# A change to a kernel

A Trainium2 kernel in raw Bass. Each change is traced through the code before it is run; then its result is given, and at the end why.

## The inputs

From the reference program:

~~~python
kernel_name = 'mk_xattn_ffn_d4_seqx_r4_b090d6'
~~~

The reference program's inputs, by name, type and shape:

~~~text
x: float32 [2, 1024, 256]
ctx_1024: float32 [2, 77, 256]
fside_Bx16xSxS2_0: float32 [2, 16, 1024, 77]
mask_Bx1xS2_ik0: int32 [2, 1, 77]
mask_Bx1xSxS2_bf0: bool [2, 1, 1024, 77]
L0_xattn_Wq: float32 [1024, 256]
L0_xattn_bq: float32 [1024]
L0_xattn_Wk: float32 [1024, 256]
L0_xattn_bk: float32 [1024]
L0_xattn_Wv: float32 [1024, 256]
L0_xattn_bv: float32 [1024]
L0_xattn_Wo: float32 [256, 1024]
L0_xattn_bo: float32 [256]
L0_ffn_W_in: float32 [256, 1024]
L0_ffn_b_in: float32 [1024]
L0_ffn_W_out: float32 [1024, 256]
L0_ffn_b_out: float32 [256]
L1_xattn_Wq: float32 [256, 256]
L1_xattn_Wk: float32 [256, 256]
L1_xattn_Wv: float32 [256, 256]
L1_xattn_Wo: float32 [256, 256]
L1_xattn_W1: float32 [1024, 256]
L1_xattn_b1: float32 [1024]
L1_xattn_W2: float32 [256, 1024]
L1_xattn_b2: float32 [256]
L1_xattn_g1: float32 [256]
L1_xattn_be1: float32 [256]
L1_xattn_g2: float32 [256]
L1_xattn_be2: float32 [256]
L1_ffn_ln1_g: float32 [256]
L1_ffn_ln1_b: float32 [256]
L1_ffn_w_qkv: float32 [256, 768]
L1_ffn_b_qkv: float32 [768]
L1_ffn_w_o: float32 [256, 256]
L1_ffn_b_o: float32 [256]
L1_ffn_ln2_g: float32 [256]
L1_ffn_ln2_b: float32 [256]
L1_ffn_gate_w: float32 [256, 8]
L1_ffn_gate_b: float32 [8]
L1_ffn_W1: float32 [8, 256, 1024]
L1_ffn_b1: float32 [8, 1024]
L1_ffn_W2: float32 [8, 1024, 256]
L1_ffn_b2: float32 [8, 256]
L2_ffn_Wg: float32 [256, 8]
L2_ffn_bg: float32 [8]
L2_ffn_W1: float32 [8, 256, 1024]
L2_ffn_b1: float32 [8, 1024]
L2_ffn_W2: float32 [8, 1024, 256]
L2_ffn_b2: float32 [8, 256]
L3_xattn_wq: float32 [256, 256]
L3_xattn_bq: float32 [256]
L3_xattn_wk: float32 [256, 256]
L3_xattn_bk: float32 [256]
L3_xattn_wv: float32 [256, 256]
L3_xattn_bv: float32 [256]
L3_xattn_wo: float32 [256, 256]
L3_xattn_bo: float32 [256]
L3_ffn_Wr: float32 [256, 8]
L3_ffn_br: float32 [8]
L3_ffn_W1: float32 [8, 256, 1024]
L3_ffn_W2: float32 [8, 1024, 256]
~~~

## The kernel

This version passes the check below. Parts that the changes do not touch are left out, as marked.

~~~python
from contextlib import ExitStack, nullcontext
import concourse.bass as bass
from concourse import mybir
ALU = mybir.AluOpType
ACT = mybir.ActivationFunctionType
F32 = mybir.dt.float32
BF16 = mybir.dt.bfloat16
I32 = mybir.dt.int32
U8 = mybir.dt.uint8
AX = mybir.AxisListType.X
P = 128
BATCH, SEQ, D = 2, 1024, 256
TOK = BATCH * SEQ
NT = TOK // P
KD = D // P
# ... lines 16 to 18 left out
HEADS, DK = 16, 16
FF = 1024
FB = FF // P
EXPERTS = 8
CH = 512
NCH = TOK // CH
ROW = D + EXPERTS
PLACES = (EXPERTS * NT + 2) * P
RING = 4
EPS = 1e-5
# ... lines 29 to 32 left out
class Core:
    def __init__(self, nc, ctx, dram):
        self.nc, self.dram = nc, dram
        sb = lambda name, shape, dt=F32: ctx.enter_context(nc.sbuf_tensor(name, shape, dt))
        self.x = sb("x_resid", [P, NT, D])
        self.rows = sb("x_norm", [P, NT, ROW])
        self.xn = self.rows[:, :, 0:D]
        self.xnT = sb("x_normT", [P, KD, TOK])
        self.ctxT = sb("ctxT_sb", [P, KD, BATCH * KEYS])
        self.ident = sb("ident", [P, P])
        self.ps = ctx.enter_context(nc.psum_tensor("banks", [P, 8, CH], F32))
# ... lines 44 to 47 left out
    def semaphore(self, ctx, name):
# ... lines 49 to 56 left out
def bcast(ap, n):
    return ap.unsqueeze(0).broadcast_to([n] + list(ap.shape))
def load_inputs(core):
    nc, dram = core.nc, core.dram
    core.inputs_in = core.lasting_semaphore("inputs_in")
# ... lines 62 to 64 left out
class Loads:
    def __init__(self, core, ctx, name):
        self.core, self.ctx, self.name = core, ctx, name
        self.arrived, self.total = core.lasting_semaphore(f"{name}_in"), 0
        self.at = {}
    def place(self, n, shape, dt=F32):
# ... lines 71 to 74 left out
    def load(self, n, shape, source, dt=F32):
        self.at[n] = self.ctx.enter_context(self.core.nc.sbuf_tensor(f"{self.name}_{n}", shape, dt))
        self.core.nc.sync.dma_start(self.at[n][:], source).then_inc(self.arrived, 16)
        self.total += 16
    def wait(self, eng):
        eng.wait_ge(self.arrived, self.total)
    def __getitem__(self, n):
        return self.at[n]
def load_affine(core, ctx, name, gain, shift):
    loads = Loads(core, ctx, name)
    loads.load("gain", [P, KD], gain)
    loads.load("shift", [P, KD], shift)
    return loads
def layer_norm(core, name, src, dst, dstT=None, affineT=None, gain=None, shift=None, first=False, fetch=None):
    nc = core.nc
    with ExitStack() as ctx:
        sb = lambda n, shape, dt=F32: ctx.enter_context(nc.sbuf_tensor(f"{name}_{n}", shape, dt))
        sem = lambda n: core.semaphore(ctx, f"{name}_{n}")
        stats, moments = sb("stats", [P, NT, 6]), sb("moments", [P, NT, 2])
        std, rstd = sb("std", [P, NT]), sb("rstd", [P, NT])
        stats_done, moments_done, std_done, rstd_done = sem("stats"), sem("moments"), sem("std"), sem("rstd")
# ... lines 96 to 100 left out
            g_bc, s_bc = sb("gain", [P, D]), sb("shift", [P, D])
        block = core.stage(ctx)
        @block.sync
        def _(sp):
            if fetch is not None:
                fetch(sp)
            if gain is not None:
                sp.dma_start(g_bc[:], bcast(gain, P)).then_inc(gains_in, 16)
                sp.dma_start(s_bc[:], bcast(shift, P)).then_inc(gains_in, 16)
                sp.wait_ge(gains_in, 32)
# ... lines 111 to 147 left out
        def _(act):
            act.wait_ge(moments_done, NT + 1)
            act.activation(std[:], moments[:, :, 1], ACT.Sqrt).then_inc(std_done, 1)
            if dstT is not None:
                if affineT is not None:
                    affineT.wait(act)
                for g in range(NCH):
                    act.wait_ge(transposed, 2 * g + 1)
                    evacuate(act, True, g, 0).then_inc(evacuated, 1)
        if dstT is not None:
            @block.tensor
            def _(pe):
                for g in range(NCH):
                    pe.wait_ge(tile_normed, 4 * g + 4)
                    for k in range(KD):
                        for j in range(4):
                            mm = pe.transpose(core.ps[:, 2 * g + k, j * P:(j + 1) * P],
                                              dst[:, 4 * g + j, k * P:(k + 1) * P], core.ident[:])
                        mm.then_inc(transposed, 1)
# ... lines 167 to 171 left out
        block = core.stage(ctx)
        @block.tensor
        def _(pe):
            for g in range(NCH):
                for k in range(KD):
                    for j in range(4):
                        mm = pe.transpose(core.ps[:, 2 * g + k, j * P:(j + 1) * P],
                                          src[:, 4 * g + j, k * P:(k + 1) * P], core.ident[:])
                    mm.then_inc(transposed, 1)
        @block.vector
        def _(dve):
            for g in range(NCH):
                dve.wait_ge(transposed, 2 * g + 2)
                dve.tensor_copy(dstT[:, 1, g * CH:(g + 1) * CH], core.ps[:, 2 * g + 1, :]).then_inc(evacuated, 1)
        @block.scalar
        def _(act):
            for g in range(NCH):
                act.wait_ge(transposed, 2 * g + 1)
                act.copy(dstT[:, 0, g * CH:(g + 1) * CH], core.ps[:, 2 * g, :]).then_inc(evacuated, 1)
class QueryAttentionWeights:
    def __init__(self, core, ctx):
        self.dram = core.dram
# ... lines 194 to 203 left out
        dram = self.dram
# ... lines 205 to 214 left out
        self.dram = core.dram
        sb = lambda n, shape, dt=F32: ctx.enter_context(core.nc.sbuf_tensor(f"qw_{n}", shape, dt))
        self.loads = Loads(core, ctx, "q")
# ... lines 218 to 223 left out
        self.amax, self.scale, self.inv = sb("amax", [P, 2 * FB]), sb("scale", [P, 2 * FB]), sb("inv", [P, 2 * FB])
    def fetch(self, sp):
        dram = self.dram
# ... lines 227 to 230 left out
def query_softmax_attention(core, w, quant):
    nc, dram, ps = core.nc, core.dram, core.ps
    W = BATCH * KEYS
    SCALE = 64 ** -0.5
    with ExitStack() as ctx:
        sb = lambda n, shape, dt=F32: ctx.enter_context(nc.sbuf_tensor(f"a0_{n}", shape, dt))
        sem = lambda n: core.semaphore(ctx, f"a0_{n}")
# ... lines 238 to 247 left out
        s_mm, chain, bias_ready, exp_done, v_ready, y_mm, y_sb = (
            sem("s_mm"), sem("chain"), sem("bias"), sem("exp"), sem("v"), sem("y_mm"), sem("y_sb"))
        w_in_whole, wT_mm, wT_sb = sem("w_in_whole"), sem("wT_mm"), sem("wT_sb")
        block = core.stage(ctx)
# ... lines 252 to 325 left out
        def _(dve):
# ... lines 327 to 331 left out
            def weight_scales(i, wt):
                half = slice(i * FB, (i + 1) * FB)
# ... lines 334 to 372 left out
def quantised_ffn(core, quant):
    nc, dram, ps = core.nc, core.dram, core.ps
    x, xn, xnT = core.x, core.xn, core.xnT
    with ExitStack() as ctx:
        sb = lambda n, shape, dt=F32: ctx.enter_context(nc.sbuf_tensor(f"q_{n}", shape, dt))
        sem = lambda n: core.semaphore(ctx, f"q_{n}")
        stats, moments = sb("stats", [P, NT, 6]), sb("moments", [P, NT, 2])
        std, rstd = sb("std", [P, NT]), sb("rstd", [P, NT])
# ... lines 381 to 383 left out
        shifted = sb("shifted", [P, 2, KD, CH])
        x_high, x_low = sb("x_high", [P, KD, TOK], BF16), sb("x_low", [P, KD, TOK], BF16)
        hid = sb("hid", [P, FB, TOK])
        hmaxes, hmax = sb("hmaxes", [P, FB * NCH]), sb("hmax", [P, 1])
        stats_done, moments_done, std_done, rstd_done, tile_normed = sem("stats"), sem("moments"), sem("std"), sem("rstd"), sem("normed")
        chain, xT_mm, xT_sb, xmax_done, xred, scales_done, xq_done = (
            sem("chain"), sem("xT_mm"), sem("xT_sb"), sem("xmax"), sem("xred"), sem("scales"), sem("xq"))
        h_mm, h_sb, hred, hmax_done, hq_done, bias_done, y_mm, y_sb = (
            sem("h_mm"), sem("h_sb"), sem("hred"), sem("hmax"), sem("hq"), sem("bias"), sem("y_mm"), sem("y_sb"))
        block = core.stage(ctx)
        @block.gpsimd
        def _(pool):
            pool.wait_ge(xmax_done, NCH + 1)
            pool.partition_all_reduce(xs[:, 0:1], xmax[:, 0:1], P, bass.bass_isa.ReduceOp.max).then_inc(xred, 1)
            pool.wait_ge(tile_normed, NT)
            pool.tensor_tensor(x[:], x[:], quant.b_out[:].unsqueeze(1).broadcast_to([P, NT, D]), ALU.add).then_inc(bias_done, 1)
            pool.wait_ge(hmax_done, FB * NCH + 1)
            pool.partition_all_reduce(hs[:, 0:1], hmax[:, 0:1], P, bass.bass_isa.ReduceOp.max).then_inc(hred, 1)
# ... lines 402 to 497 left out
        def _(act):
            act.wait_ge(moments_done, NT + 1)
            act.activation(std[:], moments[:, :, 1], ACT.Sqrt).then_inc(std_done, 1)
            for g in range(NCH):
                for k in range(KD):
                    act.wait_ge(xT_mm, KD * g + k + 1)
                    act.copy(xnT[:, k, g * CH:(g + 1) * CH], ps[:, 2 * g + k, :]).then_inc(xT_sb, 1)
            act.wait_ge(scales_done, 1)
            for n in range(FB * NCH):
                c, f = n // FB, n % FB
                act.wait_ge(h_mm, n + 1)
                act.activation(hid[:, f, c * CH:(c + 1) * CH], ps[:, n % 4, :], ACT.Gelu, bias=quant.b_in[:, f:f + 1],
                               scale=worth[:, f:f + 1]).then_inc(h_sb, 1)
def load_headed_cross_attention(core, ctx, name, wqT, wkT, wvT, woT, mask=None, bq=None, bk=None, bv=None):
    loads = Loads(core, ctx, name)
# ... lines 513 to 523 left out
def headed_cross_attention(core, name, w, out, bias=None):
    nc, dram, ps = core.nc, core.dram, core.ps
    W = BATCH * KEYS
    HW = 4 * KEYS
    QUADS, QROWS = 4, 2 * DK
    with ExitStack() as ctx:
        sb = lambda n, shape, dt=F32: ctx.enter_context(nc.sbuf_tensor(f"{name}_{n}", shape, dt))
        sem = lambda n: core.semaphore(ctx, f"{name}_{n}")
# ... lines 532 to 556 left out
        s_mm, s_sb, chain, max_done, s_ready, exp_done, pT_mm, pT_sb, sums_done, rs_done, rT_mm, o_mm, oT_sb, y_mm, y_sb = (
            sem(x) for x in ("s_mm", "s_sb", "chain", "max", "s_ready", "exp", "pT_mm", "pT_sb", "sums", "rs", "rT_mm", "o_mm", "oT_sb", "y_mm", "y_sb"))
        block = core.stage(ctx)
        @block.sync
        def _(sp):
            w.wait(sp)
            if bias is not None:
                for t in range(NT):
                    if t >= 3:
                        sp.wait_ge(s_sb, t - 2)
                    sp.dma_start(bt[:, t % 3, :, :], bias[t]).then_inc(bias_in[t % 3], 16)
# ... lines 568 to 594 left out
        def _(dve):
# ... lines 596 to 600 left out
            w.wait(dve)
# ... lines 602 to 634 left out
            def scores(t):
# ... lines 636 to 644 left out
                else:
                    for k in range(KD):
                        half = s[:, i, 8 * k:8 * k + 8, :].rearrange("p (r h) n -> p r h n", r=QUADS)
# ... lines 648 to 660 left out
            def normalise(t):
                dve.wait_ge(o_mm, t + 1)
                dve.wait_ge(rT_sb, t + 1)
                if t >= 2:
                    dve.wait_ge(y_mm, t - 1)
                dve.tensor_tensor(oT[:, t % 2].rearrange("p k n -> p (k n)"), ps[:, 6, 0:KD * P], rsT[:, t % 2, :], ALU.mult).then_inc(oT_sb, 1)
            def add_projection(t):
                dve.wait_ge(y_mm, t + 1)
                dve.tensor_tensor(out[:, t, :], out[:, t, :], ps[:, 7, 0:D], ALU.add).then_inc(y_sb, 1)
# ... lines 670 to 686 left out
        def _(act):
            w.wait(act)
            for n in range(KD * NCH):
                act.wait_ge(q_mm, n + 1)
                out_, in_ = qT[:, n // NCH, (n % NCH) * CH:(n % NCH + 1) * CH], ps[:, 4 + n % 4, :]
                if projection_bias:
                    act.activation(out_, in_, ACT.Identity, bias=bqT[:, n // NCH:n // NCH + 1]).then_inc(q_sb, 1)
# ... lines 694 to 707 left out
            def widen_reciprocals(t):
# ... lines 709 to 711 left out
                act.copy(rs[:, t % 2], rs_one[:, t % 2, :].unsqueeze(2).broadcast_to([P, HEADS, DK])).then_inc(rs_wide, 1)
# ... lines 713 to 728 left out
        def _(pe):
            w.wait(pe)
# ... lines 731 to 751 left out
            pe.wait_ge(q_sb, KD * NCH)
# ... lines 753 to 763 left out
            def turn_reciprocals(t):
                pe.wait_ge(rs_wide, t + 1)
                if t:
                    pe.wait_ge(rT_sb, t)
                    pe.wait_ge(y_sb, t)
# ... lines 769 to 771 left out
            def project(t):
                pe.wait_ge(oT_sb, t + 1)
                if t:
                    pe.wait_ge(y_sb, t)
                for k in range(KD):
                    mm = pe.matmul(ps[:, 7, 0:D], oT[:, t % 2, k, :], w["wo"][:, k, :], start=(k == 0), stop=(k == KD - 1))
                mm.then_inc(y_mm, 1)
# ... lines 779 to 812 left out
def load_plain_cross_attention(core, ctx):
    loads = Loads(core, ctx, "a2")
# ... lines 815 to 817 left out
def plain_cross_attention(core, inputs):
    nc, dram, ps = core.nc, core.dram, core.ps
    with ExitStack() as ctx:
        sb = lambda n, shape, dt=F32: ctx.enter_context(nc.sbuf_tensor(f"a2_{n}", shape, dt))
        sem = lambda n: core.semaphore(ctx, f"a2_{n}")
# ... lines 823 to 827 left out
        s_mm, chain, s_ready, exp_done, rs_done, pT_mm, pT_sb, y_mm, y_sb = (
            sem(x) for x in ("s_mm", "chain", "s_ready", "exp", "rs", "pT_mm", "pT_sb", "y_mm", "y_sb"))
        block = core.stage(ctx)
        PER = 4
        @block.sync
        def _(sp):
            inputs.wait(sp)
        @block.tensor
        def _(pe):
            for t in range(NT):
                for k in range(KD):
                    mm = pe.matmul(ps[:, t // PER, (t % PER) * KEYS:(t % PER + 1) * KEYS], core.xnT[:, k, t * P:(t + 1) * P],
                                   core.ctxT[:, k, (t // 8) * KEYS:(t // 8 + 1) * KEYS], start=(k == 0), stop=(k == KD - 1))
                if t % PER == PER - 1:
                    mm.then_inc(s_mm, 1)
            inputs.wait(pe)
            pe.wait_ge(exp_done, NT)
            for g in range(NT // 4):
                for j in range(4):
                    mm = pe.transpose(ps[0:KEYS, 4 + g, j * P:(j + 1) * P], p[:, 4 * g + j, :], core.ident[:])
                mm.then_inc(pT_mm, 1)
            for t in range(NT):
                pe.wait_ge(pT_sb, t // 4 + 1)
                if t >= 4:
                    pe.wait_ge(y_sb, t - 3)
                pe.matmul(ps[:, t % 4, 0:D], pT[:, t, :], ctx_sb[:, t // 8, :], start=True, stop=True).then_inc(y_mm, 1)
        @block.scalar
        def _(act):
            for t in range(NT):
                act.wait_ge(s_ready, t // 8 + 1)
                act.activation(p[:, t, :], s[:, t, :], ACT.Exp, accum_out=sums[:, t:t + 1]).then_inc(exp_done, 1)
            for g in range(NT // 4):
                act.wait_ge(pT_mm, g + 1)
                act.copy(pT[:, 4 * g:4 * g + 4, :], ps[0:KEYS, 4 + g, :].rearrange("p (t n) -> p t n", n=P)).then_inc(pT_sb, 1)
        @block.vector
        def _(dve):
            count = [0]
            def link(ins):
                count[0] += 1
                ins.then_inc(chain, 1)
                dve.wait_ge(chain, count[0])
            inputs.wait(dve)
            link(dve.tensor_scalar(mf[:], mi[:], NEG, None, ALU.mult))
            for b in range(BATCH):
                dve.wait_ge(s_mm, 2 * b + 2)
                sb_ = s[:, 8 * b:8 * b + 8, :]
                for c in range(2):
                    link(dve.scalar_tensor_tensor(s[:, 8 * b + 4 * c:8 * b + 4 * c + 4, :],
                                                  ps[:, 2 * b + c, 0:PER * KEYS].rearrange("p (t k) -> p t k", k=KEYS),
                                                  D ** -0.5, mf[:, b, :].unsqueeze(1).broadcast_to([P, 4, KEYS]), ALU.mult, ALU.add))
                link(dve.tensor_reduce(mx[:, 8 * b:8 * b + 8], sb_, AX, ALU.max))
                dve.tensor_tensor(sb_, sb_, mx[:, 8 * b:8 * b + 8].unsqueeze(2).broadcast_to([P, 8, KEYS]), ALU.subtract).then_inc(s_ready, 1)
            dve.wait_ge(exp_done, NT)
            link(dve.reciprocal(rs[:], sums[:]))
            for t in range(NT):
# ... lines 883 to 942 stand in the diff
    table = dram["scratch_rows"][0:TOK + 1, :]
    joined = src is not x
    local = kind == "threshold"
    G = {"top2": 2, "threshold": EXPERTS, "top1": 1}[kind]
    S = min(G * NT + EXPERTS, EXPERTS * NT)
    W = NT if local else S
    COLS = G * W if local else W
    with ExitStack() as ctx:
        sb = lambda n, shape, dt=F32: ctx.enter_context(nc.sbuf_tensor(f"{name}_{n}", shape, dt))
        sem = lambda n: core.semaphore(ctx, f"{name}_{n}")
        w1_sb, w2_sb = sb("w1", [P, EXPERTS, KD, FF]), sb("w2", [P, EXPERTS, FB, D])
        b1_sb = sb("b1", [P, EXPERTS, FB]) if b1 is not None else None
        wg_sb, bg_sb, rank = sb("wg", [P, KD, EXPERTS]), sb("bg", [P, EXPERTS]), sb("rank", [P, EXPERTS])
        lane, counting = sb("lane", [P, 1]), sb("counting", [P, EXPERTS * NT + 2])
        if affine is not None:
            g_sb, s_sb = sb("gain", [P, KD]), sb("shift", [P, KD])
        stats, moments = sb("stats", [P, NT, 6]), sb("moments", [P, NT, 2])
        std, rstd = sb("std", [P, NT]), sb("rstd", [P, NT])
        ones_b, before_b, lanes_b = sb("ones_b", [P, P], BF16), sb("before_b", [P, P], BF16), sb("lanes_b", [P, P], BF16)
        tiles_b, back_b = sb("tiles_b", [P, W], BF16), sb("back_b", [P, NT], BF16)
        earlier, pad_row = sb("earlier", [P, EXPERTS, EXPERTS]), sb("pad_row", [1, ROW])
        if not local:
            m1, m2, r1, e2 = (sb(n, [P, NT]) for n in ("m1", "m2", "r1", "e2"))
# ... lines 966 to 973 left out
        weight, row_ids, bias = sb("weight", [P, RING]), sb("row_ids", [P, RING], I32), sb("bias", [P, 2, FB])
# ... lines 975 to 980 left out
        before = y[:, 0, 0:P]
# ... lines 982 to 986 left out
        lane_hits = xnT[:, 0, :].bitcast(BF16).rearrange("p (u t n) -> p u t n", u=2, t=NT)
        if b2 is not None:
# ... lines 989 to 994 left out
        w1_tile = xnT[:].rearrange("p u (k f) -> p u k f", k=KD)
        stats_done, moments_done, std_done, rstd_done, tile_normed = sem("stats"), sem("moments"), sem("std"), sem("rstd"), sem("normed")
        transposed, evac_act, evac_dve, added = sem("transposed"), sem("evac_act"), sem("evac_dve"), sem("added")
        params_in, stored, x_stored, pad_ready, made, x_in = (
            sem("params_in"), sem("stored"), sem("x_stored"), sem("pad_ready"), sem("made"), sem("x_in"))
        expert_in, experts_ready = [sem(f"expert_in{v}") for v in range(4)], sem("experts_ready")
        g_mm, chain, act_in, act_out, w_done, chosen_done, rank_mm = (
            sem("g_mm"), sem("chain"), sem("act_in"), sem("act_out"), sem("w"), sem("chosen"), sem("rank_mm"))
        b2_split, parts_done, lanes_done, table_mm, ids_done = (
            sem("b2_split"), sem("parts"), sem("lanes"), sem("table_mm"), sem("ids"))
        ids_in, ids_seen, tail_in, y_free, y_taken, acc_in = (
            sem("ids_in"), sem("ids_seen"), sem("tail"), sem("y_free"), sem("y_taken"), sem("acc_in"))
        rT_mm, rT_sb, h_mm, hT_sb, y_mm, y_sb, w1_in = (
            sem(n) for n in ("rT_mm", "rT_sb", "h_mm", "hT_sb", "y_mm", "y_sb", "w1_in"))
        y_out = core.lasting_semaphore(f"{name}_y_out")
        rows_in = [core.lasting_semaphore(f"{name}_rows_in{v}") for v in range(RING)]
        block = core.stage(ctx)
        R_BANK, H_BANK, Y_BANK, RANK_BANK, TABLE_BANK = (0, 7), (1, 3), (5, 6), 5, 6
# ... lines 1013 to 1034 left out
        def _(sp):
            for e in range(EXPERTS + 4):
                if e >= 4:
                    sp.wait_ge(expert_in[e % 4], e // 4 * 32)
                    sp.sem_inc(experts_ready, 1)
                if e < EXPERTS:
                    sp.dma_start(w1_sb[:, e, :, :], w1[e].rearrange("(k p) f -> p k f", p=P)).then_inc(expert_in[e % 4], 16)
                    sp.dma_start(w2_sb[:, e, :, :], w2[e].rearrange("(f p) d -> p f d", p=P)).then_inc(expert_in[e % 4], 16)
            sp.wait_ge(acc_in, 1)
            if not last:
                sp.dma_start(x[:], stream.rearrange("(t p) d -> p t d", p=P)).then_inc(x_in, 16)
                sp.wait_ge(x_in, 16)
        @block.gpsimd
        def _(pool):
# ... lines 1049 to 1053 left out
            pool.tensor_copy(ids[:, COLS:COLS + 3], pad_id[:].broadcast_to([P, 3])).then_inc(made, 1)
            pool.wait_ge(params_in, PARAMS)
            pool.tensor_copy(before_b[:], before).then_inc(made, 1)
# ... lines 1057 to 1060 left out
            if b2 is not None:
# ... lines 1062 to 1068 left out
                pool.tensor_tensor(b2_rest, b2_rest, b2_parts[:], ALU.subtract).then_inc(b2_split, 1)
# ... lines 1070 to 1072 left out
                pool.tensor_tensor(b2_rest[0:1], b2_rest[0:1], b2_parts[0:1], ALU.subtract).then_inc(b2_split, 1)
# ... lines 1074 to 1087 left out
            def add_rows(s, u, v, i, last_pair):
# ... lines 1089 to 1092 left out
                pool.wait_ge(y_sb, s + 3)
# ... lines 1094 to 1112 left out
        def _(pe):
# ... lines 1114 to 1160 left out
            def second(s, u, e):
                pe.wait_ge(hT_sb, s * 2 + 5)
                pe.wait_ge(y_sb, s + 1)
# ... lines 1164 to 1169 left out
                mm.then_inc(y_mm, 1)
# ... lines 1171 to 1195 left out
        def _(dve):
# ... lines 1197 to 1209 left out
            for t in range(NT):
                dve.bn_stats(stats[:, t, :], src[:, t, :]).then_inc(stats_done, 1)
            for t in range(NT):
                dve.wait_ge(stats_done, t + 1)
                dve.bn_aggr(moments[:, t, :], stats[:, t, :]).then_inc(moments_done, 1)
            dve.wait_ge(moments_done, NT)
            dve.tensor_scalar(moments[:, :, 1], moments[:, :, 1], EPS, None, ALU.add).then_inc(moments_done, 1)
            dve.wait_ge(std_done, 1)
            dve.reciprocal(rstd[:], std[:]).then_inc(rstd_done, 1)
# ... lines 1219 to 1221 left out
            for t in range(NT):
                dve.tensor_scalar(xn[:, t, :], src[:, t, :], moments[:, t, 0:1], rstd[:, t:t + 1], ALU.subtract, ALU.mult).then_inc(tile_normed, 1)
# ... lines 1224 to 1238 left out
            if kind == "top2":
# ... lines 1240 to 1243 left out
                dve.tensor_tensor(m2[:], m2[:], m1[:], ALU.subtract).then_inc(act_in, 1)
# ... lines 1245 to 1414 left out
def load_projections(core, ctx):
    loads = Loads(core, ctx, "sp")
# ... lines 1417 to 1420 left out
def self_attention(core, w, acc):
    nc, dram, ps = core.nc, core.dram, core.ps
    KT = SEQ // P
    NP = BATCH * HEADS // 2
    with ExitStack() as ctx:
        sb = lambda n, shape, dt=F32: ctx.enter_context(nc.sbuf_tensor(f"sa_{n}", shape, dt))
        sem = lambda n: core.semaphore(ctx, f"sa_{n}")
# ... lines 1428 to 1440 left out
                sem2("mm"), sem2("high"), sem2("rest"), sem2("middle"), sem2("split"), [sem2("stored0"), sem2("stored1")],
# ... lines 1442 to 1448 left out
            def _(sp):
                w.wait(sp)
                def store_steps(m):
                    j, b = 2 + m // 2, m % 2
                    sp.wait_ge(d_split, m + 1)
                    for i in range(PARTS):
                        sp.dma_start(parts_d[i, (j % 2) * P:(j % 2 + 1) * P, b * CH:(b + 1) * CH], part_d[i][:, m % 2, :]).then_inc(d_stored[m % 2], 16)
                for n in range(NQ):
                    j, c = n // NCH, n % NCH
                    sp.wait_ge(split, n + 1)
                    for i in range(PARTS):
                        sp.dma_start(parts[j // 2, i, (j % 2) * P:(j % 2 + 1) * P, c * CH:(c + 1) * CH], part[i][:, n % 2, :]).then_inc(stored[n % 2], 16)
                    if n >= K0 + 3 and n % 2:
                        store_steps((n - K0 - 3) // 2)
                store_steps(3)
                for u in range(2):
                    sp.wait_ge(stored[u], NQ // 2 * 48)
                    sp.wait_ge(d_stored[u], 2 * 48)
            @block.tensor
            def _(pe):
                w.wait(pe)
                for n in range(NQ):
                    j, c = n // NCH, n % NCH
                    if n >= 4:
                        pe.wait_ge(rest_done, n - 3)
                    if n >= K0 + 4:
                        pe.wait_ge(k_sb, n - K0 - 3)
                    for k in range(KD):
                        mm = pe.matmul(ps[:, n % 4, :], wqkv[:, k, j * P:(j + 1) * P], core.xnT[:, k, c * CH:(c + 1) * CH],
                                       start=(k == 0), stop=(k == KD - 1))
                    mm.then_inc(mm_done, 1)
                for t in range(NT):
                    if t >= 4:
                        pe.wait_ge(v_sb, t - 3)
                    for k in range(KD):
                        mm = pe.matmul(ps[:, 4 + t % 4, 0:D], core.xnT[:, k, t * P:(t + 1) * P], wqkv[:, k, 2 * D:3 * D],
                                       start=(k == 0), stop=(k == KD - 1))
                    mm.then_inc(v_mm, 1)
            @block.gpsimd
            def _(pool):
                pool.memset(vh[:, :, :, DK:DK + 1], 1.0).then_inc(ones, 1)
# ... lines 1490 to 1574 left out
        with ExitStack() as c3:
            sb3 = lambda n, shape, dt=F32: c3.enter_context(nc.sbuf_tensor(f"sh_{n}", shape, dt))
            sem3 = lambda n: core.semaphore(c3, f"sh_{n}")
            U = 4
# ... lines 1579 to 1655 left out
            def _(pool):
                for u in range(U):
                    pool.memset(ks[u][SR:SR + PARTS, :, :], 1.0).then_inc(ones_in, 1)
            def first_pass(pe, s, c):
                u, h, t, half = s % U, c // (2 * KT), c // 2 % KT, c % 2
# ... lines 1661 to 1670 left out
            def _(pe):
                pe.wait_ge(ones_in, U)
                def turn_maxima(s):
                    pe.wait_ge(m_split, s + 1)
                    bank_free(pe, ("m", s, 0))
                    pe.transpose(ps[0:2 * KT, bank["m", s, 0], 0:P], m32[:], core.ident[:]).then_inc(mT_mm, 1)
# ... lines 1677 to 1727 left out
            def _(act):
# ... lines 1729 to 1743 left out
                for s in range(NP):
                    for n in range(s * 2 * KT, (s + 1) * 2 * KT):
# ... lines 1746 to 1750 left out
                        act.activation(pT[:, n % 4, :, :], ps[:, B_BANK + 2 * (n % 2):B_BANK + 2 * (n % 2) + 2, :], ACT.Exp,
                                       scale=DK ** -0.5).then_inc(exp_done, 1)
# ... lines 1753 to 1757 left out
            def _(dve):
# ... lines 1759 to 1763 left out
                def reduce_scores(s, chunks):
                    for c in chunks:
                        n = s * NA + c
                        h, t, half = c // (2 * KT), c // 2 % KT, c % 2
                        col = h * KT + t
                        if c // 2 not in RISING[s]:
                            dve.wait_ge(a_mm, n + 1)
                            dve.tensor_reduce(mhalf[:, s % 2, half, col:col + 1], ps[:, bank["a", s, c], :], AX, ALU.max).then_inc(a_max, 1)
# ... lines 1772 to 1779 left out
                def maxima_rows(s):
# ... lines 1781 to 1787 left out
                    dve.tensor_tensor(mT[:, 2, :], mrest[:], mT[:, 1, :], ALU.subtract).then_inc(mT_sb, 1)
# ... lines 1789 to 1822 left out
def token_projection(core, name, w, b, acc):
    nc, ps = core.nc, core.ps
    with ExitStack() as ctx:
        w_sb = ctx.enter_context(nc.sbuf_tensor(f"{name}_w", [P, KD, D], F32))
        b_sb = ctx.enter_context(nc.sbuf_tensor(f"{name}_b", [P, D], F32))
        loaded, bias_done, y_mm, y_sb = (core.semaphore(ctx, f"{name}_{n}") for n in ("loaded", "bias", "y_mm", "y_sb"))
        block = core.stage(ctx)
        @block.sync
        def _(sp):
            sp.dma_start(w_sb[:], w.rearrange("(k p) d -> p k d", p=P)).then_inc(loaded, 16)
            sp.dma_start(b_sb[:], bcast(b, P)).then_inc(loaded, 16)
            sp.wait_ge(loaded, 32)
        @block.tensor
        def _(pe):
            pe.wait_ge(loaded, 32)
            for t in range(NT):
                if t >= 4:
                    pe.wait_ge(y_sb, t - 3)
                for k in range(KD):
                    mm = pe.matmul(ps[:, t % 4, 0:D], core.xnT[:, k, t * P:(t + 1) * P], w_sb[:, k, :], start=(k == 0), stop=(k == KD - 1))
                mm.then_inc(y_mm, 1)
        @block.vector
        def _(dve):
            dve.wait_ge(loaded, 32)
            dve.tensor_tensor(acc[:], acc[:], b_sb[:].unsqueeze(1).broadcast_to([P, NT, D]), ALU.add).then_inc(bias_done, 1)
            dve.wait_ge(bias_done, 1)
            for t in range(NT):
                dve.wait_ge(y_mm, t + 1)
                dve.tensor_tensor(acc[:, t, :], acc[:, t, :], ps[:, t % 4, 0:D], ALU.add).then_inc(y_sb, 1)
def add_to(core, name, dst, src, row=None):
    nc = core.nc
    with ExitStack() as ctx:
        done = core.semaphore(ctx, f"{name}_done")
        if row is not None:
            row_sb = ctx.enter_context(nc.sbuf_tensor(f"{name}_row", [P, D], F32))
            src = row_sb[:].unsqueeze(1).broadcast_to([P, NT, D])
        loaded = core.semaphore(ctx, f"{name}_loaded")
        block = core.stage(ctx)
        @block.sync
        def _(sp):
            if row is not None:
                sp.dma_start(row_sb[:], bcast(row, P)).then_inc(loaded, 16)
                sp.wait_ge(loaded, 16)
        @block.vector
        def _(dve):
            if row is not None:
                dve.wait_ge(loaded, 16)
            dve.tensor_tensor(dst[:], dst[:], src if row is not None else src[:], ALU.add).then_inc(done, 1)
def store_output(core):
    nc = core.nc
    with ExitStack() as ctx:
        stored = core.semaphore(ctx, "out_stored")
        block = core.stage(ctx)
        @block.sync
        def _(sp):
            sp.dma_start(core.dram["out"].rearrange("b (t p) d -> p (b t) d", p=P), core.x[:]).then_inc(stored, 16)
            sp.wait_ge(stored, 16)
def program(nc, dram, stages=range(1, 9)):
    with ExitStack() as ctx:
        core = Core(nc, ctx, dram)
        x, xn, xnT = core.x, core.xn, core.xnT
        load_inputs(core)
        if 1 in stages:
            with ExitStack() as layer:
                quant = QuantisedWeights(core, layer)
                with ExitStack() as attention:
                    weights = QueryAttentionWeights(core, attention)
                    def fetch_layer(sp):
                        weights.fetch(sp)
                        quant.fetch(sp)
                    layer_norm(core, "n0", x, xn, xnT, first=True, fetch=fetch_layer)
                    query_softmax_attention(core, weights, quant)
                quantised_ffn(core, quant)
        if 3 in stages:
            with ExitStack() as layer:
# ... lines 1898 to 1919 stand in the diff
        if 5 in stages:
            with ExitStack() as layer:
                inputs = load_plain_cross_attention(core, layer)
                layer_norm(core, "n8", x, xn, xnT)
                plain_cross_attention(core, inputs)
        if 6 in stages:
            routed_layer(core, "m2", "threshold", x, dram["scratch_acc"], ACT.Relu, dram["L2_Wg"], dram["L2_bg"],
                         dram["L2_W1"], dram["L2_b1"], dram["L2_W2"], dram["L2_b2"])
        if 7 in stages:
            with ExitStack() as layer:
                inputs = load_headed_cross_attention(core, layer, "a3", *(dram[f"L3_w{n}"] for n in "qkvo"), mask=dram["mask_bf"],
                                                     bq=dram["L3_bq"], bk=dram["L3_bk"], bv=dram["L3_bv"])
                layer_norm(core, "n10", x, xn, xnT)
                add_to(core, "bo3", x, None, row=dram["L3_bo"])
                headed_cross_attention(core, "a3", inputs, x)
        if 8 in stages:
            routed_layer(core, "m3", "top1", x, dram["out"].rearrange("b s d -> (b s) d"), ACT.Gelu, dram["L3_Wr"], dram["L3_br"],
                         dram["L3_W1"], None, dram["L3_W2"], last=True)
        else:
            store_output(core)
def laid_out(inputs):
    import numpy as np
    g = lambda n: np.asarray(inputs[n])
    t = lambda n: np.ascontiguousarray(np.swapaxes(np.asarray(inputs[n]), -1, -2))
# ... lines 1944 to 1947 left out
    a["bias"] = np.ascontiguousarray(g("fside_Bx16xSxS2_0").reshape(BATCH, HEADS, SEQ // P, P, KEYS).transpose(0, 2, 3, 1, 4)
# ... lines 1949 to 1960 left out
    a["L1_W1T"], a["L1_W2T"] = t("L1_xattn_W1"), t("L1_xattn_W2")
    a["L1_b1"] = g("L1_xattn_b1")
    for n in ("b2", "g1", "be1", "g2", "be2"):
        a[f"L1_{n}"] = g(f"L1_xattn_{n}")
    for n in ("ln1_g", "ln1_b", "ln2_g", "ln2_b", "gate_w", "gate_b", "W1", "b1", "W2", "b2"):
        a[f"L1f_{n}"] = g(f"L1_ffn_{n}")
    a["L1f_wqkv"], a["L1f_bqkv"], a["L1f_wo"], a["L1f_bo"] = (g(f"L1_ffn_{n}") for n in ("w_qkv", "b_qkv", "w_o", "b_o"))
    for n in ("Wg", "bg", "W1", "b1", "W2", "b2"):
# ... lines 1969 to 2004 left out
    dram = {n: nc.dram_tensor(n, a.shape, _mybir.dt.from_np(a.dtype), kind="ExternalInput").ap() for n, a in arrays.items()}
# ... lines 2006 to 2010 left out
~~~

## The check

Each version is built for the chip and then run in the instruction-level simulator with its race detector on. The run must end, and the outputs must be finite and agree with the reference within bounds. A version can fail by a data race, a semaphore race, a deadlock, NaN or inf, wrong values, a read of memory that it has not written, or a refusal by the build. The simulator fills memory that was never written with NaN and refuses most reads of bytes that still belong to an earlier tile.

## Change 1, to the kernel above

~~~diff
--- before.py
+++ after.py
@@ -883,60 +883,225 @@
                 dve.wait_ge(y_mm, t + 1)
                 dve.scalar_tensor_tensor(core.x[:, t, :], ps[:, t % 4, 0:D], rs[:, t:t + 1], core.x[:, t, :],
                                          ALU.mult, ALU.add).then_inc(y_sb, 1)
-def load_feed_forward(core, ctx, name, w1, b1, w2):
+def load_feed_forward(core, ctx, name, w1, b1, w2, b2, gain, shift):
     loads = Loads(core, ctx, name)
     loads.load("w1", [P, KD, FF], w1.rearrange("(k p) f -> p k f", p=P))
     loads.load("b1", [P, FB], b1)
     loads.load("w2", [P, FB, D], w2.rearrange("(f p) d -> p f d", p=P))
+    loads.load("b2", [P, D], bcast(b2, P))
+    loads.load("gain", [P, D], bcast(gain, P))
+    loads.load("shift", [P, D], bcast(shift, P))
     return loads
-def feed_forward(core, name, w, func, acc):
+def feed_forward_between_norms(core, name, w, before, after, func):
     nc, ps = core.nc, core.ps
+    x, xn, xnT = core.x, core.xn, core.xnT
     with ExitStack() as ctx:
+        sb = lambda n, shape, dt=F32: ctx.enter_context(nc.sbuf_tensor(f"{name}_{n}", shape, dt))
         sem = lambda n: core.semaphore(ctx, f"{name}_{n}")
-        hid = ctx.enter_context(nc.sbuf_tensor(f"{name}_hid", [P, 2, FB, CH], F32))
+        hid = sb("hid", [P, 2, FB, CH])
+        entry = sb("entry", [P, NT, D])
+        centred, leaving = sb("centred", [P, 2, D]), sb("leaving", [P, 4, D])
+        stats, moments, rstd = sb("stats", [P, NT, 6]), sb("moments", [P, NT, 2]), sb("rstd", [P, NT])
+        stats2, moments2, rstd2 = sb("stats2", [P, NT, 6]), sb("moments2", [P, NT, 2]), sb("rstd2", [P, NT])
+        stats3, moments3, rstd3 = sb("stats3", [P, NT, 6]), sb("moments3", [P, NT, 2]), sb("rstd3", [P, NT])
         h_mm, h_sb, y_mm, y_sb = sem("h_mm"), sem("h_sb"), sem("y_mm"), sem("y_sb")
-        HB, YB = 4, 4
+        entry_stats, entry_moments, entry_rstd, entered = sem("entry_stats"), sem("entry_moments"), sem("entry_rstd"), sem("entered")
+        entry_mm, entry_act, entry_dve = sem("entry_mm"), sem("entry_act"), sem("entry_dve")
+        shifted, biased = sem("shifted"), sem("biased")
+        out_stats, out_moments, out_rstd, centred_done, x_done = sem("out_stats"), sem("out_moments"), sem("out_rstd"), sem("centred"), sem("x")
+        x_stats, x_moments, x_rstd, x_normed = sem("x_stats"), sem("x_moments"), sem("x_rstd"), sem("x_normed")
+        n_stats, n_moments, n_rstd, left = sem("n_stats"), sem("n_moments"), sem("n_rstd"), sem("left")
+        left_mm, left_act, left_dve = sem("left_mm"), sem("left_act"), sem("left_dve")
+        half, half_set, entry_eps, out_eps, x_eps, n_eps = sb("half", [P, 1]), sem("half"), sem("entry_eps"), sem("out_eps"), sem("x_eps"), sem("n_eps")
+        HB, Y_BANK, T_BANK, YB = 4, 4, 6, 4
         block = core.stage(ctx)
         @block.tensor
         def _(pe):
-            w.wait(pe)
+            def enter(g):
+                pe.wait_ge(entered, 4 * g + 4)
+                if g >= 2:
+                    pe.wait_ge(entry_act, g - 1)
+                    pe.wait_ge(entry_dve, g - 1)
+                for k in range(KD):
+                    for j in range(4):
+                        mm = pe.transpose(ps[:, Y_BANK + 2 * (g % 2) + k, j * P:(j + 1) * P], entry[:, 4 * g + j, k * P:(k + 1) * P], core.ident[:])
+                    mm.then_inc(entry_mm, 1)
             def first(c):
+                pe.wait_ge(entry_act, c + 1)
+                pe.wait_ge(entry_dve, c + 1)
                 for f in range(FB):
                     n = c * FB + f
                     if n >= HB:
                         pe.wait_ge(h_sb, n - HB + 1)
                     for k in range(KD):
                         mm = pe.matmul(ps[:, f % HB, :], w["w1"][:, k, f * P:(f + 1) * P],
-                                       core.xnT[:, k, c * CH:(c + 1) * CH], start=(k == 0), stop=(k == KD - 1))
+                                       xnT[:, k, c * CH:(c + 1) * CH], start=(k == 0), stop=(k == KD - 1))
                     mm.then_inc(h_mm, 1)
             def second(c):
                 pe.wait_ge(h_sb, (c + 1) * FB)
                 for j in range(YB):
-                    if c:
-                        pe.wait_ge(y_sb, (c - 1) * YB + j + 1)
+                    t = c * YB + j
+                    if t >= 2:
+                        pe.wait_ge(y_sb, t - 1)
                     for f in range(FB):
-                        mm = pe.matmul(ps[:, HB + j, 0:D], hid[:, c % 2, f, j * P:(j + 1) * P], w["w2"][:, f, :],
+                        mm = pe.matmul(ps[:, Y_BANK + t % 2, 0:D], hid[:, c % 2, f, j * P:(j + 1) * P], w["w2"][:, f, :],
                                        start=(f == 0), stop=(f == FB - 1))
                     mm.then_inc(y_mm, 1)
+                    if t >= 4:
+                        leave(t - 4)
+            def leave(t):
+                pe.wait_ge(left, t + 1)
+                if t >= 2:
+                    pe.wait_ge(left_act, t - 1)
+                    pe.wait_ge(left_dve, t - 1)
+                for k in range(KD):
+                    mm = pe.transpose(ps[:, T_BANK + t % 2, k * P:(k + 1) * P], leaving[:, t % 4, k * P:(k + 1) * P], core.ident[:])
+                mm.then_inc(left_mm, 1)
+            enter(0)
+            enter(1)
+            w.wait(pe)
             first(0)
+            enter(2)
+            enter(3)
             for c in range(NCH):
                 if c + 1 < NCH:
                     first(c + 1)
+                if c == 0:
+                    pe.wait_ge(entry_act, NCH)
+                    pe.wait_ge(entry_dve, NCH)
                 second(c)
+            for t in range(NT - 4, NT):
+                leave(t)
         @block.scalar
         def _(act):
+            before.wait(act)
             w.wait(act)
-            for c in range(NCH):
+            after.wait(act)
+            def entry_turned(g):
+                act.wait_ge(entry_mm, 2 * g + 1)
+                act.activation(xnT[:, 0, g * CH:(g + 1) * CH], ps[:, Y_BANK + 2 * (g % 2), :], ACT.Identity, bias=before["shift"][:, 0:1],
+                               scale=before["gain"][:, 0:1]).then_inc(entry_act, 1)
+            def hidden(c):
                 if c >= 2:
                     act.wait_ge(y_mm, (c - 1) * YB)
                 for f in range(FB):
                     act.wait_ge(h_mm, c * FB + f + 1)
                     act.activation(hid[:, c % 2, f, :], ps[:, f % HB, :], func, bias=w["b1"][:, f:f + 1]).then_inc(h_sb, 1)
+            def left_turned(t):
+                act.wait_ge(left_mm, t + 1)
+                act.activation(xnT[:, 0, t * P:(t + 1) * P], ps[:, T_BANK + t % 2, 0:P], ACT.Identity, bias=after["shift"][:, 0:1],
+                               scale=after["gain"][:, 0:1]).then_inc(left_act, 1)
+            entry_turned(0)
+            entry_turned(1)
+            hidden(0)
+            entry_turned(2)
+            entry_turned(3)
+            for c in range(NCH):
+                if c + 1 < NCH:
+                    hidden(c + 1)
+                for t in range(4 * c - 4, 4 * c):
+                    if t >= 0:
+                        left_turned(t)
+            for t in range(NT - 4, NT):
+                left_turned(t)
+        @block.gpsimd
+        def _(pool):
+            w.wait(pool)
+            pool.memset(half[:], -0.5).then_inc(half_set, 1)
+            pool.wait_ge(half_set, 1)
+            pool.wait_ge(entry_moments, NT)
+            pool.tensor_scalar(rstd[:], moments[:, :, 1], EPS, None, ALU.add).then_inc(entry_eps, 1)
+            pool.wait_ge(entry_eps, 1)
+            pool.tensor_tensor(rstd[:], rstd[:], half[:].broadcast_to([P, NT]), ALU.pow).then_inc(entry_rstd, 1)
+            pool.wait_ge(entered, NT)
+            pool.tensor_tensor(xn, xn, w["b2"][:].unsqueeze(1).broadcast_to([P, NT, D]), ALU.add).then_inc(biased, 1)
+            pool.tensor_tensor(x[:], x[:], w["shift"][:].unsqueeze(1).broadcast_to([P, NT, D]), ALU.add).then_inc(shifted, 1)
+            def inverse_deviation(u, spread, inverse, ready, eps_added, done):
+                pool.wait_ge(ready, u + 1)
+                pool.tensor_scalar(inverse[:, u:u + 1], spread[:, u, 1:2], EPS, None, ALU.add).then_inc(eps_added, 1)
+                pool.wait_ge(eps_added, u + 1)
+                pool.tensor_tensor(inverse[:, u:u + 1], inverse[:, u:u + 1], half[:], ALU.pow).then_inc(done, 1)
+            for t in range(NT + 2):
+                if t < NT:
+                    inverse_deviation(t, moments, rstd, out_moments, out_eps, out_rstd)
+                if 1 <= t < NT + 1:
+                    inverse_deviation(t - 1, moments2, rstd2, x_moments, x_eps, x_rstd)
+                if 2 <= t:
+                    inverse_deviation(t - 2, moments3, rstd3, n_moments, n_eps, n_rstd)
         @block.vector
         def _(dve):
-            for t in range(NT):
-                dve.wait_ge(y_mm, t + 1)
-                dve.tensor_tensor(acc[:, t, :], acc[:, t, :], ps[:, HB + t % YB, 0:D], ALU.add).then_inc(y_sb, 1)
+            before.wait(dve)
+            w.wait(dve)
+            after.wait(dve)
+            for t in range(NT):
+                dve.bn_stats(stats[:, t, :], xn[:, t, :]).then_inc(entry_stats, 1)
+            for t in range(NT):
+                dve.wait_ge(entry_stats, t + 1)
+                dve.bn_aggr(moments[:, t, :], stats[:, t, :]).then_inc(entry_moments, 1)
+            dve.wait_ge(entry_rstd, 1)
+            def entry_turned(g):
+                dve.wait_ge(entry_mm, 2 * g + 2)
+                dve.tensor_scalar(xnT[:, 1, g * CH:(g + 1) * CH], ps[:, Y_BANK + 2 * (g % 2) + 1, :], before["gain"][:, 1:2],
+                                  before["shift"][:, 1:2], ALU.mult, ALU.add).then_inc(entry_dve, 1)
+            for g in range(NCH):
+                for t in range(4 * g, 4 * g + 4):
+                    dve.tensor_scalar(entry[:, t, :], xn[:, t, :], moments[:, t, 0:1], rstd[:, t:t + 1],
+                                      ALU.subtract, ALU.mult).then_inc(entered, 1)
+                if g:
+                    entry_turned(g - 1)
+            entry_turned(NCH - 1)
+            dve.wait_ge(biased, 1)
+            dve.wait_ge(shifted, 1)
+            dve.wait_ge(entered, NT)
+            for t in range(NT + 5):
+                a, b, c, d, e = t, t - 1, t - 2, t - 3, t - 5
+                has = lambda u: 0 <= u < NT
+                if has(a):
+                    dve.wait_ge(y_mm, a + 1)
+                    dve.tensor_tensor(xn[:, a, :], xn[:, a, :], ps[:, Y_BANK + a % 2, 0:D], ALU.add).then_inc(y_sb, 1)
+                if has(b):
+                    dve.wait_ge(out_moments, b + 1)
+                    if b >= 2:
+                        dve.wait_ge(x_done, b - 1)
+                    dve.scalar_tensor_tensor(centred[:, b % 2, :], xn[:, b, :], moments[:, b, 0:1], w["gain"][:],
+                                             ALU.subtract, ALU.mult).then_inc(centred_done, 1)
+                if has(c):
+                    dve.wait_ge(x_rstd, c + 1)
+                    dve.tensor_scalar(xn[:, c, :], x[:, c, :], moments2[:, c, 0:1], rstd2[:, c:c + 1],
+                                      ALU.subtract, ALU.mult).then_inc(x_normed, 1)
+                if has(a):
+                    dve.wait_ge(y_sb, a + 1)
+                    dve.bn_stats(stats[:, a, :], xn[:, a, :]).then_inc(out_stats, 1)
+                if has(b):
+                    dve.wait_ge(out_rstd, b + 1)
+                    dve.wait_ge(centred_done, b + 1)
+                    dve.scalar_tensor_tensor(x[:, b, :], centred[:, b % 2, :], rstd[:, b:b + 1], x[:, b, :],
+                                             ALU.mult, ALU.add).then_inc(x_done, 1)
+                if has(c):
+                    dve.wait_ge(x_normed, c + 1)
+                    dve.bn_stats(stats3[:, c, :], xn[:, c, :]).then_inc(n_stats, 1)
+                if has(a):
+                    dve.wait_ge(out_stats, a + 1)
+                    dve.bn_aggr(moments[:, a, :], stats[:, a, :]).then_inc(out_moments, 1)
+                if has(b):
+                    dve.wait_ge(x_done, b + 1)
+                    dve.bn_stats(stats2[:, b, :], x[:, b, :]).then_inc(x_stats, 1)
+                if has(c):
+                    dve.wait_ge(n_stats, c + 1)
+                    dve.bn_aggr(moments3[:, c, :], stats3[:, c, :]).then_inc(n_moments, 1)
+                if has(b):
+                    dve.wait_ge(x_stats, b + 1)
+                    dve.bn_aggr(moments2[:, b, :], stats2[:, b, :]).then_inc(x_moments, 1)
+                if has(d):
+                    dve.wait_ge(n_rstd, d + 1)
+                    if d >= 4:
+                        dve.wait_ge(left_mm, d - 3)
+                    dve.tensor_scalar(leaving[:, d % 4, :], xn[:, d, :], moments3[:, d, 0:1], rstd3[:, d:d + 1],
+                                      ALU.subtract, ALU.mult).then_inc(left, 1)
+                if has(e):
+                    dve.wait_ge(left_mm, e + 1)
+                    dve.tensor_scalar(xnT[:, 1, e * P:(e + 1) * P], ps[:, T_BANK + e % 2, P:2 * P], after["gain"][:, 1:2],
+                                      after["shift"][:, 1:2], ALU.mult, ALU.add).then_inc(left_dve, 1)
 def routed_layer(core, name, kind, src, stream, func, gate_w, gate_b, w1, b1, w2, b2=None, affine=None, last=False):
     nc, dram, ps = core.nc, core.dram, core.ps
     x, xn, xnT = core.x, core.xn, core.xnT
@@ -1898,22 +2063,15 @@
                 inputs = load_headed_cross_attention(core, layer, "a1", *(dram[f"L1_W{n}T"] for n in "qkvo"))
                 layer_norm(core, "n2", x, xn, xnT)
                 headed_cross_attention(core, "a1", inputs, xn, bias=dram["bias"])
-            with ExitStack() as layer:
-                affineT = load_affine(core, layer, "a3n", dram["L1_g1"], dram["L1_be1"])
-                inputs = load_feed_forward(core, layer, "f1", dram["L1_W1T"], dram["L1_b1"], dram["L1_W2T"])
-                with nc.sbuf_tensor("l1_h", [P, NT, D], F32) as h:
-                    layer_norm(core, "n3", xn, h, xnT, affineT=affineT)
-                add_to(core, "b2", xn, None, row=dram["L1_b2"])
-                feed_forward(core, "f1", inputs, ACT.Gelu, xn)
-            layer_norm(core, "n4", xn, xn, gain=dram["L1_g2"], shift=dram["L1_be2"])
-            add_to(core, "r1", x, xn)
         if 4 in stages:
             with ExitStack() as layer:
-                affineT = load_affine(core, layer, "a6n", dram["L1f_ln1_g"], dram["L1f_ln1_b"])
+                affine6 = load_affine(core, layer, "a6n", dram["L1f_ln1_g"], dram["L1f_ln1_b"])
                 projections = load_projections(core, layer)
-                layer_norm(core, "n5", x, xn)
-                with nc.sbuf_tensor("l1f_h", [P, NT, D], F32) as h:
-                    layer_norm(core, "n6", xn, h, xnT, affineT=affineT)
+                with ExitStack() as inner:
+                    affine3 = load_affine(core, inner, "a3n", dram["L1_g1"], dram["L1_be1"])
+                    inputs = load_feed_forward(core, inner, "f1", dram["L1_W1T"], dram["L1_b1"], dram["L1_W2T"], dram["L1_b2"],
+                                               dram["L1_g2"], dram["L1_be2"])
+                    feed_forward_between_norms(core, "f1", inputs, affine3, affine6, ACT.Gelu)
                 self_attention(core, projections, xn)
             routed_layer(core, "m1", "top2", xn, dram["scratch_acc"], ACT.Relu, dram["L1f_gate_w"], dram["L1f_gate_b"],
                          dram["L1f_W1"], dram["L1f_b1"], dram["L1f_W2"], dram["L1f_b2"], affine=(dram["L1f_ln2_g"], dram["L1f_ln2_b"]))
~~~

### Trace

1. Hunks in order.
- `load_feed_forward` gains three `[P, D]` broadcast loads: `b2`, `gain`, `shift`.
- `feed_forward` becomes `feed_forward_between_norms`. It adds an entry norm, an output norm with residual, two further norms, and transposes into `xnT`, and puts the second matmul on two banks. New names: `entry`, `centred`, `leaving`, three sets of statistics, `half`, about thirty semaphores, and banks 0-3 (hidden), 4-5 (`Y_BANK`), 6-7 (`T_BANK`).
- `program` drops n3, b2, f1, n4, r1, n5 and n6, and calls the fused stage inside the layer holding `affine6` and `projections`.

2. Is the mathematics kept? n3 was LN(xn) with affine into `xnT`, which is now `entry` plus the gain/shift evacuation. The b2 add is the Pool add into `xn`. n4 then r1 was x += LN(xn)*g2+be2. Pool adds `w["shift"]` to `x`, and DVE adds `centred * rstd`, where `centred` is (xn-mean)*gain. n5 was xn = LN(x), now the `moments2`/`rstd2` step. n6 was LN of that with ln1 affine, now `moments3`, `leaving` and `after`. `self_attention` receives `xn` and `xnT` as before. The values agree.

3. Space: the core holds about 50 KiB. The loads add 8192+32+8192+3072 bytes, `hid` 32768, `entry` 16384, `centred` and `leaving` 6144, statistics under 2 KiB. Projections are mostly cut, though `wqkv` is 6144 bytes. The sum is far below 208 KiB.

4. New operands. `half[:].broadcast_to([P, NT])` follows a form used in `pad_id[:].broadcast_to([P, 3])`. Pool operands are all SBUF, so the ban on PSUM for GpSimd is kept. `ALU.pow` on Pool: the Trainium skill does not say whether it is supported, and no printed line forbids or confirms it. `half` is written by memset, and `pool.wait_ge(half_set, 1)` precedes its read.

5. Entry phase. DVE puts 16 increments on `entry_stats` and 16 on `entry_moments`. Pool waits 16, writes `rstd`, waits `entry_eps`, and applies pow. DVE waits `entry_rstd`. For g=0 `entered` reaches 4, and `enter(0)` writes banks 4, 5. `enter(1)` waits 8 and writes 6, 7. `enter(2)` waits `entry_act` 1 and `entry_dve` 1 before banks 4, 5. `enter(3)` waits 2. ACT waits 1, 3, 5, 7 and reads the even bank; DVE waits 2, 4, 6, 8 and reads the odd one. Each bank has one reader. `enter(2)` follows `first(0)` on PE, and ACT's `hidden(0)` precedes `entry_turned(2)`, so there is no circle.

6. Is Pool's bias add ordered with DVE's reads of `xn`? `pool.wait_ge(entered, NT)` follows all 16 entry reads, and DVE waits `biased` and `shifted` before it touches `xn` or `x` again. Closed.

7. Hidden and second matmul. `first(c)` waits `entry_act` and `entry_dve` at c+1. Block n waits `h_sb` n-3, which frees bank n%4. `hidden(2)` waits `y_mm` 4, so `second(0)` has read `hid[:, 0]`; `hidden(3)` waits 8. Before `second(0)` PE waits for all four entry evacuations, so banks 4-7 are free. Tile t waits `y_sb` t-1, which is the read of tile t-2 in the same bank.

8. DVE pipeline, trip t=0: `y_mm` 1, add, `y_sb`, stats, aggregate. Trip 1: a=1; b=0 waits `out_moments` 1, writes `centred[0]`, waits `out_rstd` 1, writes `x[0]`, waits `x_done` 1, takes stats and aggregates. Trip 2: c=0 waits `x_rstd` 1, overwrites `xn[0]`, then forms `moments3`. The overwrite follows `centred_done` 1, waited in trip 1. Trip 3: d=0 waits `n_rstd` 1 and writes `leaving[0]`. Trip 5: e=0 waits `left_mm` 1. `centred` reuse at b=2 waits `x_done` 1; `leaving` reuse at d=4 waits `left_mm` 1. The Vector page says the DRAIN does not make a same-engine read after write safe, and every such pair here has a wait.

9. Does Pool fall into a circle with this? Pool trip t serves out(t), x(t-1), n(t-2), all produced in DVE trip t. DVE trip t needs out(t-1), x(t-2), n(t-3) from Pool trip t-1. The last n, tile 15, is Pool trip 17 (`NT + 2` trips), read in DVE trip 18. The counts match. `rstd` and `moments` reuse follows `entered` NT.

10. PE and leave. `leave(u)` comes after tile u+4 and needs `left` u+1, made in DVE trip u+3, which needs `y_mm` u+4. It needs `left_dve` u-1, made in trip u+3 as well. DVE trip t waits `left_mm` t-4, from `leave(t-5)`, issued after tile t-1. `leave(2)` needs `left_act` 1: ACT runs `hidden(2)`, then `left_turned(0..3)`, and only then `hidden(3)`. `hidden(2)` needs `first(2)`, issued before `second(1)`. In the last phase, `leave(15)` needs `left_dve` 14 (trip 18), and trip 20 closes e=15. No deadlock.

11. `xnT` reuse: `left_turned(0)` overwrites chunk 0, read by `first(0)`. `leave(0)` follows `first(2)` on PE, and matmuls complete in order, so `left_mm` covers the read. `leave(4)` follows `first(3)`.

12. Suspicion in `T_BANK`: ACT reads `ps[:, T_BANK + t % 2, 0:P]` and DVE reads columns `P:2 * P` of the same bank, both released by `left_mm` t+1. Are the two reads ordered? No line orders them. PE waits for both before rewriting the bank, so no write meets a read. The Trainium skill's PSUM page says that reads by ScalarE and VectorE of one bank and quadrant at the same time collide, even on disjoint columns. On the chip this is a real exposure. DVE reads late in trip e+5 and ACT in bursts after `hidden`, so overlap is possible but not certain. Whether the check counts two reads of disjoint columns as a conflict is not shown; the bytes themselves have no conflicting access.

13. Loads: every engine that uses `w`, `before` or `after` waits for it, and PE's `w.wait(pe)` precedes `first(0)`. `projections` is waited for in `self_attention`. The body of `core.stage` is left out, so the barrier between stages is not visible here.

14. Weighing: values, counts, reuse and deadlock all close. The riskiest new access is the shared `T_BANK` read. Its data side is closed by PE's `left_act` and `left_dve` waits, while its bank side stays open and would appear as a bank conflict. `pow` on Pool is a smaller risk. The forecast is a pass, with the data race letter as the main alternative.

Verdict before the run: it passes the check (chance of passing: 62 in 100).

### Result

The version failed with a data race.

~~~text
PsumBankConflict: PSUM bank conflict (core 0): DVE READ(banks) and the earlier Activation READ(banks) both use PSUM bank 6, partitions 0-31, and nothing orders them: the earlier instruction is Activation instruction #222 and engine DVE is only synchronized with Activation instructions through #217.
Prior Instruction I-3414 : ACT Activation wait:S[f1_left_mm]>=1 out=[dt.float32@x_normT_set:[[4096, 128], [1, 128]]] in=[dt.float32@banks_set+3072:[[4096, 128], [1, 128]], dt.float32@a6n_shift_set:[[2, 128], [1, 1]], dt.float32@a6n_gain_set:[[2, 128], [1, 1]], 0] func=ActivationFunctionType.Identity  update:S[f1_left_act]++1
Current Instruction I-3862 : DVE TensorScalarPtr wait:S[f1_left_mm]>=1 out=[dt.float32@x_normT_set+2048:[[4096, 128], [1, 128]]] in=[dt.float32@banks_set+3200:[[4096, 128], [1, 128]], dt.float32@a6n_gain_set+1:[[2, 128], [1, 1]], dt.float32@a6n_shift_set+1:[[2, 128], [1, 1]]] op0=AluOpType.mult reverse0=False op1=AluOpType.add reverse1=False apply_transpose=False is_tensor_scalar_addr=False is_scalar_tensor_tensor=False is_tensor_tensor_scan=False negate_second_output=False  update:S[f1_left_dve]++1
~~~

## Trying a fix

Step 12 found it. The message's bank 6 is `T_BANK`; I-3414 is `left_turned(0)`, I-3862 DVE's e=0 read. Both wait only `f1_left_mm`>=1, and DVE knows Activation only through #217, not #222. DVE needs `left_act` e+1.

~~~diff
--- before.py
+++ after.py
@@ -1101,4 +1101,5 @@
                 if has(e):
                     dve.wait_ge(left_mm, e + 1)
+                    dve.wait_ge(left_act, e + 1)
                     dve.tensor_scalar(xnT[:, 1, e * P:(e + 1) * P], ps[:, T_BANK + e % 2, P:2 * P], after["gain"][:, 1:2],
                                       after["shift"][:, 1:2], ALU.mult, ALU.add).then_inc(left_dve, 1)
~~~

DVE's read of tile e now follows ACT's, and `leave(e + 2)` already waits for both. The risk is a circle: trip e+5 now waits for ACT, whose `hidden(2)` and `hidden(3)` precede `left_turned(0)` and `left_turned(4)`. Those need `y_mm` 4 and 8, which earlier DVE trips release, and `first(2)` and `first(3)`, issued before `leave(0)` and `leave(4)`. No circle follows. A later numerical fault, such as Pool's `pow`, remains possible but unlikely. Chance of passing: 88 in 100.

The patched version passed the check.

The pass confirms that the added `left_act` wait closes the conflict and no deadlock follows; it is a cure of the order, not run on a chip. `left_mm` e+1 is now implied by it. Given up is the overlap of the two reads of a tile: DVE's trip 5 now waits behind the rest of `hidden(2)`, trip 9 behind `hidden(3)`. The check reported no other fault in the patched version.

## Why change 1 failed

The rule is the Trainium skill's PSUM page's: two engines that access one bank and quadrant at the same time collide, read against read and disjoint columns included. At tile 0 DVE knew ACT only through `h_sb` 20, by way of `first(2)` and `y_mm` 6. Before the change, the printed stage that turns `src` into `dstT` had one reader per bank; the body of `evacuate`, which `layer_norm` uses, is left out. On a chip overlapping reads risk an error and wrong data.

The trace in hindsight. Step 12 found the exact pair and its missing order, then left it open: "Whether the check counts two reads of disjoint columns as a conflict is not shown". Step 14 ranked this below a pass. The check lists data races, the PSUM page states the read-read rule, and the result counts the PSUM bank conflict as a data race.

Step 12 also weighed whether the reads would overlap in time ("possible but not certain"). The check asks only whether something orders them.

Step 5 had applied the right test to the entry phase, "Each bank has one reader". Carried over to `T_BANK`, that test fails at once, and only an order between the two reads could have stood in for it.

Step 4 left `pow` on Pool open, and step 14 called it a smaller risk. The patched version keeps it, so it did not fail this check.

To carry over. When a change lets ScalarE and VectorE read one PSUM bank in the same quadrant, as with the two transposed halves here, look for an ordering between the two reads as well as between each read and the next PE write. Disjoint columns do not help; a wait between the two reads, or one bank per reading engine, does.
